# A change to a kernel

A Trainium2 kernel in Tile for eight cores. Each change is traced through the code before it is run; then its result is given, and at the end why.

## The inputs

From the reference program:

~~~python
kernel_name = 'mk_metaformer_d1_conv_nchw256_r4_0c400a'
_drawn_inputs = setup_float32
def setup_float32(seed: int=0):
    np.random.seed(seed)
    _w = jnp.asarray
    def _rec_inputs():
        import jax
        import jax.numpy as jnp
        _gk = jax.random.key(0)
        x = -0.0003957 + 1 * jax.random.normal(jax.random.fold_in(_gk, 1), (16, 64, 56, 56), jnp.float32)
        return x
    x = _rec_inputs()
    def _L0_conv_setup():
        import jax, jax.numpy as jnp
        import numpy as np
        B, C, H, W = (16, 64, 56, 56)
        K = 7
        G = 16
        RR = 4
        CR = C // RR
        EPS = 1e-05
        key = jax.random.key(0)
        ks = jax.random.split(key, 7)
        s1 = 1.0 / np.sqrt(C)
        s2 = 1.0 / np.sqrt(CR)
        return {'x': jax.random.normal(ks[0], (B, C, H, W), jnp.float32), 'w1': jax.random.uniform(ks[1], (CR, C), jnp.float32, -s1, s1), 'b1': jax.random.uniform(ks[2], (CR,), jnp.float32, -s1, s1), 'gamma': jnp.ones((CR,), jnp.float32), 'beta': jnp.zeros((CR,), jnp.float32), 'w2': jax.random.uniform(ks[3], (K * K * G, CR), jnp.float32, -s2, s2), 'b2': jax.random.uniform(ks[4], (K * K * G,), jnp.float32, -s2, s2)}
    _L0_conv_all = _L0_conv_setup()
    _L0_conv_in = {k: v for k, v in _L0_conv_all.items() if k in ('w1', 'b1', 'gamma', 'beta', 'w2', 'b2')}
    del _L0_conv_all
    def _L0_ffn_setup():
        import jax, jax.numpy as jnp
        import numpy as np
        TOP_K = 2
        key = jax.random.key(0)
        ks = jax.random.split(key, 4)
        B, L, D, H, E = (8, 1024, 64, 256, 8)
        s = 0.02
        return {'x': jax.random.normal(ks[0], (B, L, D), jnp.float32), 'Wg': jax.random.normal(ks[1], (D, E), jnp.float32) * s, 'bg': jnp.zeros((E,), jnp.float32), 'W1': jax.random.normal(ks[2], (E, D, H), jnp.float32) * s, 'b1': jnp.zeros((E, H), jnp.float32), 'W2': jax.random.normal(ks[3], (E, H, D), jnp.float32) * s, 'b2': jnp.zeros((E, D), jnp.float32)}
    _L0_ffn_all = _L0_ffn_setup()
    _L0_ffn_in = {k: v for k, v in _L0_ffn_all.items() if k in ('Wg', 'bg', 'W1', 'b1', 'W2', 'b2')}
    del _L0_ffn_all
    return {'x': x, 'L0_conv_w1': _L0_conv_in['w1'], 'L0_conv_b1': _L0_conv_in['b1'], 'L0_conv_gamma': _L0_conv_in['gamma'], 'L0_conv_beta': _L0_conv_in['beta'], 'L0_conv_w2': _L0_conv_in['w2'], 'L0_conv_b2': _L0_conv_in['b2'], 'L0_ffn_Wg': _L0_ffn_in['Wg'], 'L0_ffn_bg': _L0_ffn_in['bg'], 'L0_ffn_W1': _L0_ffn_in['W1'], 'L0_ffn_b1': _L0_ffn_in['b1'], 'L0_ffn_W2': _L0_ffn_in['W2'], 'L0_ffn_b2': _L0_ffn_in['b2']}
def setup_float32(seed=0):
    import zlib
    import numpy as np
    out = dict(_drawn_inputs(seed))
    spreads = {'L0_conv_gamma': (1.0, 0.2),
     'L0_conv_beta': (0.0, 0.1),
     'L0_ffn_bg': (0.0, 0.496),
     'L0_ffn_b1': (0.0, 0.8),
     'L0_ffn_b2': (0.0, 0.368)}
    factors = {'L0_conv_b1': 8.0, 'L0_ffn_Wg': 2.804, 'L0_ffn_W1': 8.0, 'L0_ffn_W2': 7.475}
    for name, (base, spread) in spreads.items():
        noise = np.random.default_rng([zlib.crc32(name.encode()), seed]).standard_normal(out[name].shape)
        drawn = base * np.exp(spread * noise) if base else spread * noise
        out[name] = jnp.asarray(drawn.astype(out[name].dtype))
    for name, factor in factors.items():
        out[name] = (out[name] * factor).astype(out[name].dtype)
    return out
def setup_inputs():
    return {k: jnp.asarray(v).astype(jnp.bfloat16) for k, v in setup_float32(0).items()}
~~~

## The kernel

This version passes the check below.

~~~python
import numpy as np
import concourse.bass as bass
import concourse.tile as tile
from concourse import mybir
BF = mybir.dt.bfloat16
F32 = mybir.dt.float32
HF = mybir.dt.float16
ACT = mybir.ActivationFunctionType
ALU = mybir.AluOpType
AX = mybir.AxisListType
H = W = 56
PX = H * W
NB = 7
TS = 448
STEPS = (4, 8, 8, 8, 8, 8, 8, 4)
NS = len(STEPS)
H0 = [sum(STEPS[:s]) for s in range(NS)]
KK = 17
M7 = 7 * KK
WP = 62
ROW = WP * 128
def input_shard_spec():
    return {"x": (("core_a", "core_b", "hbm"), None, None, None)}
def _consts():
    c = np.zeros((128, 128 + 128 + 64 + 7 + 7 * 91 + 2 * M7 + 16), np.float32)
    o = 0
    blk = np.eye(64) - 1.0 / 64
    c[0:64, 0:64] = blk
    c[64:128, 64:128] = blk
    o = 128
    c[:, o : o + 128] = np.eye(128)
    o = 256
    c[0:64, o : o + 64] = np.eye(64)
    c[64:128, o : o + 64] = np.eye(64)
    o = 320
    for w in range(7):
        c[w * KK : (w + 1) * KK, o + w] = 1.0
    o = 327
    for w in range(7):
        for i in range(7):
            for j in range(7):
                c[i * 7 + j, o + w * 91 + i * 13 + w + j] = 1.0
    o = 327 + 637
    for w in range(7):
        for k in range(KK):
            c[k, o + w * KK + k] = 1.0
    o = 327 + 637 + M7
    for p in range(112):
        h2, wc = divmod(p, 56)
        c[p, o + wc % 7 * KK : o + wc % 7 * KK + KK] = 1.0
        c[p, o + M7 + h2 * 8 + wc // 7] = 1.0
    sel = np.zeros((128, M7), np.float32)
    for w in range(7):
        for v in range(7):
            for k in range(KK):
                sel[w * KK + k, v * KK + k] = 1.0 / 56.0
    return c.astype(np.float16), sel
def kernel(tc: tile.TileContext, ins: dict, outs: list) -> None:
    nc = tc.nc
    x = ins["x"]
    out = outs[0]
    groups = [list(range(8))]
    cnp, selnp = _consts()
    cdram = nc.inline_tensor(cnp, name="k_consts")
    sdram = nc.inline_tensor(selnp, name="k_sel")
    zdram = nc.inline_tensor(np.zeros(8192, np.float16), name="k_zero")
    with (
        tc.tile_pool(name="const", bufs=1) as cp,
        tc.tile_pool(name="big", bufs=1) as bp,
        tc.tile_pool(name="work", bufs=2) as wp,
        tc.tile_pool(name="psum", bufs=1, space=bass.MemoryType.PSUM) as pp,
        tc.tile_pool(name="dram", bufs=1, space=bass.MemoryType.DRAM) as dp,
    ):
        with tc.manual_schedule(engines={mybir.EngineType.PE, mybir.EngineType.Activation, mybir.EngineType.DVE, mybir.EngineType.Pool, mybir.EngineType.SP}):
            V, S, G, P = nc.vector, nc.scalar, nc.gpsimd, nc.tensor
            x_sb = bp.tile([128, PX], BF, name="x_sb")
            xf = x[:, :, :, :].rearrange("i c h w -> (i c) (h w)")
            cst = cp.tile([128, cnp.shape[1]], HF, name="cst")
            S.dma_start(out=cst[:, 0:256], in_=cdram[:, 0:256])
            n = PX // 4
            for q in range(4):
                nc.sync.dma_start(out=x_sb[:, q * n : (q + 1) * n], in_=xf[:, q * n : (q + 1) * n])
            w1t = cp.tile([16, 64], BF, name="w1t")
            S.dma_start(out=w1t[:], in_=ins["L0_conv_w1"][:, :])
            eps_ln = cp.tile([128, 1], F32, name="eps_ln")
            V.memset(eps_ln[:], 1e-6)
            eps_bn = cp.tile([128, 1], F32, name="eps_bn")
            V.memset(eps_bn[:], 1e-5)
            warm = cp.tile([128, 1], F32, name="warm")
            S.activation(warm[:], eps_bn[:], ACT.Sqrt)
            w1m = cp.tile([16, 1], F32, name="w1m")
            w1c = cp.tile([16, 128], HF, name="w1c")
            zt = cp.tile([128, 384], HF, name="zt")
            V.memset(zt[:], 0.0)
            s_w2 = cp.tile([49, 16, KK], BF, name="s_w2")
            sel_f = cp.tile([128, M7], F32, name="sel_f")
            cen = cst[:, 0:128]
            idn = cst[:, 128:256]
            ii = cst[:, 256:320]
            sel7 = cst[:, 320:327]
            selw = cst[0:112, 327 + 637 + M7 : 327 + 637 + 2 * M7]
            msk16 = cst[0:112, 327 + 637 + 2 * M7 : 327 + 637 + 2 * M7 + 16]
            mhalf = cp.tile([128, 8], F32, name="mhalf")
            G.memset(mhalf[:], -0.5)
            wgh = cp.tile([128, 16], HF, name="wgh")
            wglo = cp.tile([128, 16], HF, name="wglo")
            G.memset(wgh[:], 0.0)
            G.memset(wglo[:], 0.0)
            b2bd = cp.tile([16, 128], BF, name="b2bd")
            G.memset(b2bd[:], 0.0)
            w1s = cp.tile([128, 2048], HF, name="w1s")
            w1p = cp.tile([128, 7 * 136], HF, name="w1p")
            V.memset(w1p[:], 0.0)
            tw = cp.tile([128, 16, 128], HF, name="tw")
            V.memset(tw[:], 0.0)
            gb = cp.tile([KK, 2], BF, name="gb")
            V.memset(gb[:, 0:1], 0.0)
            V.memset(gb[:, 1:2], 1.0)
            st = cp.tile([128, 2], F32, name="st")
            V.memset(st[:], 0.0)
            tnt = [cp.tile([128, 4, 2, 64], HF, name=f"tnt{v}") for v in range(2)]
            for v in range(2):
                V.memset(tnt[v][:, :, :, 63:64], 1.0)
            V.tensor_reduce(out=w1m[:], in_=w1t[:], axis=AX.X, op=ALU.add)
            V.tensor_scalar(out=w1m[:], in0=w1m[:], scalar1=1.0 / 64, scalar2=None, op0=ALU.mult)
            V.tensor_tensor(
                out=w1c[:].rearrange("k (i c) -> k i c", i=2), in0=w1t[:].unsqueeze(1).broadcast_to([16, 2, 64]),
                in1=w1m[:].unsqueeze(2).broadcast_to([16, 2, 64]), op=ALU.subtract,
            )
            imt = [bp.tile([128, 8 * 8 * 128], HF, name=f"im{v}") for v in range(2)]
            G.dma_start(out=s_w2[:, :, 0:16], in_=ins["L0_conv_w2"][:, :].rearrange("(t g) k -> t g k", g=16))
            G.dma_start(out=s_w2[:, :, 16:17], in_=ins["L0_conv_b2"][:].rearrange("(t g k) -> t g k", g=16, k=1))
            G.dma_start(out=cst[:, 256:], in_=cdram[:, 256:])
            w1l = cp.tile([128, 2048], BF, name="w1l")
            w1r = cp.tile([128, 2048], BF, name="w1r")
            fw1 = ins["L0_ffn_W1"]
            for i in range(2):
                G.dma_start(
                    out=w1l[64 * i : 64 * i + 64, :].rearrange("c (e h) -> c e h", e=8),
                    in_=fw1[:, :, :].rearrange("e c h -> c e h"),
                )
            last = fw1[:, 63, :]
            G.dma_start(
                out=w1r[:].rearrange("c (e h) -> c e h", e=8),
                in_=bass.AP(last.tensor, last.offset, [[0, 128], [64 * 256, 8], [1, 256]]),
            )
            img_t = dp.tile([WP, WP, 128], HF, name="img_t")
            for a in (0, 59):
                G.dma_start(
                    out=img_t[a : a + 3, :, :].rearrange("w h c -> (w h c)").rearrange("(p f) -> p f", p=128),
                    in_=zt[:, 0:186],
                )
                G.dma_start(out=img_t[3:59, a : a + 3, :].rearrange("w h c -> w (h c)"), in_=zt[0:56, :])
            G.dma_start(out=gb[0:16, 0:1], in_=ins["L0_conv_gamma"][:].rearrange("(k o) -> k o", o=1))
            G.dma_start(out=gb[0:16, 1:2], in_=ins["L0_conv_beta"][:].rearrange("(k o) -> k o", o=1))
            G.dma_start(out=sel_f[:], in_=sdram[:, :])
            wgl = cp.tile([128, 2, 8], BF, name="wgl")
            wgd = cp.tile([128, 8], F32, name="wgd")
            w2s = cp.tile([128, 16, 64], BF, name="w2s")
            G.tensor_tensor(out=w1s[:], in0=w1l[:], in1=w1r[:], op=ALU.subtract)
            xnt = bp.tile([112, 28, 128], HF, name="xnt")
            ss = wp.tile([112, 56], F32, name="ssx", bufs=1)
            sd = wp.tile([112, 56], F32, name="sdx", bufs=1)
            rs = wp.tile([112, 56], F32, name="rsx", bufs=1)
            def center(b, t):
                for j in range(4):
                    q = 4 * b + j
                    P.matmul(t[:112, j * 128 : (j + 1) * 128], x_sb[:, q * 112 : (q + 1) * 112], cen, start=True, stop=True)
                return t[:112, :]
            def hpair():
                t = pp.tile([128, 2, 512], F32, name="cx", tag="h", bufs=2)
                return [t[:, 0, :], t[:, 1, :]]
            def rstd(f):
                S.activation(sd[:, f], ss[:, f], ACT.Sqrt, bias=eps_ln[:112, :], scale=1.0 / 64)
                V.reciprocal(rs[:, f], sd[:, f])
            def normalize(b, t):
                V.tensor_tensor(
                    out=xnt[:, 4 * b : 4 * b + 4, :].rearrange("p j (i c) -> p (j i) c", i=2),
                    in0=t.rearrange("p (g c) -> p g c", c=64),
                    in1=rs[:, 8 * b : 8 * b + 8].unsqueeze(2).broadcast_to([112, 8, 64]),
                    op=ALU.mult,
                )
            def put_img(b0, b1, eng=nc.sync):
                for h2 in range(2):
                    eng.dma_start(
                        out=img_t[3:59, 3 + 8 * b0 + h2 : 3 + 8 * b1 + h2 - 1 : 2, :],
                        in_=xnt[56 * h2 : 56 * h2 + 56, 4 * b0 : 4 * b1, :],
                    )
            def load_im(s, engines=(nc.sync,)):
                rb, h0 = STEPS[s], H0[s]
                im = imt[s % 2]
                for wb in range(8):
                    src = img_t[7 * wb : 7 * wb + 13, h0 : h0 + rb + 6, :]
                    engines[wb % len(engines)].dma_start(
                        out=im[0:91, wb * rb * 128 : (wb + 1) * rb * 128],
                        in_=bass.AP(src.tensor, src.offset, [[128, 7], [ROW, 13], [1, rb * 128]]),
                    )
            for b0, nb, tag in ((0, 2, "h"), (2, 2, "h"), (4, 1, "y"), (5, 1, "y"), (6, 1, "w")):
                if nb == 2:
                    t = pp.tile([128, 2, 512], F32, name="cx", tag="h", bufs=2)
                else:
                    t = pp.tile([128, 1, 512], F32, name="cx1", tag=tag, bufs=2 if tag == "y" else 1)
                for v in range(nb):
                    center(b0 + v, t[:, v, :])
                sq = wp.tile([112, 2, 512], BF, name="sq", bufs=2)
                S.activation(sq[:, 0:nb, :], t[:112, 0:nb, :], ACT.Square)
                V.tensor_reduce(
                    out=ss[:, 8 * b0 : 8 * (b0 + nb)], in_=sq[:, 0:nb, :].rearrange("p b (g c) -> p (b g) c", c=64),
                    axis=AX.X, op=ALU.add,
                )
                if b0 == 0:
                    psw = pp.tile([128, 512], F32, name="psw", tag="m", bufs=1)
                    P.matmul(psw[:, 0:16], w1c[:], idn[0:16, 0:16], start=True, stop=True)
                    V.tensor_copy(
                        w1p[:].rearrange("p (w f) -> p w f", f=136)[:, :, 0:16],
                        psw[:, 0:16].unsqueeze(1).broadcast_to([128, 7, 16]),
                    )
                if b0 == 2:
                    rstd(slice(0, 16))
                    c2 = hpair()
                    t0 = center(0, c2[0])
                    t1 = center(1, c2[1])
                    normalize(0, t0)
                    put_img(0, 1)
            normalize(1, t1)
            put_img(1, 2)
            rstd(slice(16, 56))
            raw = [pp.tile([128, 512], F32, name=f"raw{i}", tag="y", bufs=2) for i in range(2)]
            for w in range(7):
                for i in range(2):
                    P.matmul(
                        raw[i][:M7, 0:TS], w1p[64 * i : 64 * i + 64, w * M7 : (w + 1) * M7],
                        x_sb[64 * i : 64 * i + 64, w : w + 447 * 7 + 1 : 7], start=w == 0, stop=w == 6,
                    )
            load_im(0)
            rexp, rrep, rr, rawsb = [], [], [], []
            for i in range(2):
                a = wp.tile([112, 28, 16], HF, name="rexp")
                V.tensor_tensor(
                    out=a[:], in0=rs[:, i:56:2].unsqueeze(2).broadcast_to([112, 28, 16]),
                    in1=msk16.unsqueeze(1).broadcast_to([112, 28, 16]), op=ALU.mult,
                )
                rexp.append(a)
            for i in range(2):
                a = cp.tile([128, TS], F32, name=f"rawsb{i}")
                S.copy(a[:M7, :], raw[i][:M7, 0:TS])
                rawsb.append(a)
                t = pp.tile([128, 512], F32, name="rrep", tag=("w", "m")[i], bufs=1)
                P.matmul(t[:M7, 0:TS], selw, rexp[i][:].rearrange("p q f -> p (q f)"), start=True, stop=True)
                rrep.append(t)
            for w in range(7):
                ps = pp.tile([128, 512], F32, name="ps_tw", tag="y", bufs=2)
                P.matmul(
                    ps[:91, 0 : 16 * KK], cst[0:49, 327 + w * 91 : 327 + (w + 1) * 91],
                    s_w2[:].rearrange("t g k -> t (g k)"), start=True, stop=True,
                )
                S.copy(tw[0:91, :, w * KK : (w + 1) * KK], ps[:91, 0 : 16 * KK].rearrange("p (g k) -> p g k", g=16))
            bns = cp.tile([128, 2, 6], F32, name="bns")
            for i in range(2):
                V.tensor_tensor(out=rawsb[i][:M7, :], in0=rawsb[i][:M7, :], in1=rrep[i][:M7, 0:TS], op=ALU.mult)
                V.bn_stats(bns[:M7, i, :], rawsb[i][:M7, :])
            mv = cp.tile([128, 2], F32, name="mv")
            V.bn_aggr(mv[:M7, :], bns[:M7, :, :])
            V.tensor_copy(st[:M7, 0:1], mv[:M7, 0:1])
            V.scalar_tensor_tensor(
                out=st[:M7, 1:2], in0=mv[:M7, 0:1], scalar=mv[:M7, 0:1], in1=mv[:M7, 1:2], op0=ALU.mult, op1=ALU.add
            )
            stall = cp.tile([128, 8, 2], F32, name="stall")
            with tc.collective(replica_groups=groups, shared_outs=[stall[:]], sems=1) as cc:
                (recv,) = cc.sems
                inc = cc.remote_dma_broadcast_einops(stall[:], st[:], remote_sem=recv, repeat="R p f -> S p R f")
                cc.wait_inc(recv, inc, acquire=[stall[:]])
            psg = pp.tile([128, 512], F32, name="ps_gb", tag="y", bufs=2)
            P.matmul(psg[:M7, 0:2], cst[0:KK, 327 + 637 : 327 + 637 + M7], gb[:], start=True, stop=True)
            gbr = cp.tile([128, 2], F32, name="gbr")
            V.tensor_copy(gbr[:M7, :], psg[:M7, 0:2])
            load_im(1, (nc.gpsimd, nc.sync))
            c2 = hpair()
            for b in (2, 3):
                normalize(b, center(b, c2[b % 2]))
            wg = ins["L0_ffn_Wg"]
            for i in range(2):
                G.dma_start(out=wgl[64 * i : 64 * i + 64, 0, :], in_=wg[:, :])
            wgrow = wg[63, :]
            G.dma_start(out=wgl[:, 1, :], in_=bass.AP(wgrow.tensor, wgrow.offset, [[0, 128], [1, 8]]))
            for i in range(2):
                G.dma_start(
                    out=w1s[64 * i + 63 : 64 * i + 64, :],
                    in_=ins["L0_ffn_b1"][:, :].rearrange("(o e) h -> o (e h)", o=1),
                )
            for i in range(2):
                G.dma_start(out=b2bd[8 * i : 8 * i + 8, 64 * i : 64 * i + 64], in_=ins["L0_ffn_b2"][:, :])
            for v in range(2):
                z = zdram[0:1]
                G.dma_start(out=imt[v][91:128, :], in_=bass.AP(z.tensor, z.offset, [[0, 37], [1, 8192]]))
            G.dma_start(out=w2s[:], in_=ins["L0_ffn_W2"][:, :, :].rearrange("e (a p) c -> p (e a) c", a=2))
            G.tensor_tensor(out=wgd[:], in0=wgl[:, 0, :], in1=wgl[:, 1, :], op=ALU.subtract)
            for i in range(2):
                p = slice(64 * i, 64 * i + 64)
                f = slice(8 * i, 8 * i + 8)
                G.tensor_copy(wgh[p, f], wgd[p, :])
                G.tensor_tensor(out=wglo[p, f], in0=wgd[p, :], in1=wgh[p, f], op=ALU.subtract)
            for i in range(2):
                G.dma_start(
                    out=wgh[64 * i + 63 : 64 * i + 64, 8 * i : 8 * i + 8],
                    in_=ins["L0_ffn_bg"][:].rearrange("(o e) -> o e", o=1),
                )
            psn = pp.tile([128, 512], F32, name="ps_st", tag="m", bufs=1)
            P.matmul(psn[:M7, 0:16], sel_f[:M7, :], stall[:M7].rearrange("p r f -> p (r f)"), start=True, stop=True)
            bnp = cp.tile([128, 8], F32, name="bnp")
            nv, sdb, rsd, sca, nms, shf = (bnp[:M7, j : j + 1] for j in range(6))
            tot = bnp[:M7, 6:8]
            V.tensor_reduce(out=tot, in_=psn[:M7, 0:16].rearrange("p (r f) -> p f r", f=2), axis=AX.X, op=ALU.add)
            V.scalar_tensor_tensor(out=nv, in0=tot[:, 0:1], scalar=tot[:, 0:1], in1=tot[:, 1:2], op0=ALU.mult, op1=ALU.subtract)
            V.tensor_scalar(out=nv, in0=nv, scalar1=0.0, scalar2=None, op0=ALU.min)
            S.activation(sdb, nv, ACT.Sqrt, bias=eps_bn[:M7, :], scale=-1.0)
            c2 = hpair()
            normalize(4, center(4, c2[0]))
            put_img(2, 5, S)
            V.reciprocal(rsd, sdb)
            V.tensor_tensor(out=sca, in0=gbr[:M7, 0:1], in1=rsd, op=ALU.mult)
            V.tensor_tensor(out=nms, in0=tot[:, 0:1], in1=sca, op=ALU.mult)
            V.tensor_tensor(out=shf, in0=gbr[:M7, 1:2], in1=nms, op=ALU.subtract)
            r_sb = bp.tile([128, 2, TS], F32, name="r_sb")
            for s0 in (0, 1, NS - 1):
                rb = STEPS[s0]
                n = NS - 2 if s0 == 1 else 1
                for i in range(2):
                    f = slice(8 * H0[s0], 8 * (H0[s0] + n * rb))
                    S.activation(
                        r_sb[:M7, i, f].rearrange("p (s w h) -> p s w h", w=8, h=rb),
                        rawsb[i][:M7, f].rearrange("p (s h w) -> p s w h", w=8, h=rb),
                        ACT.Relu, bias=shf, scale=sca,
                    )
            normalize(5, center(5, c2[1]))
            normalize(6, center(6, hpair()[0]))
            put_img(5, 7)
            S.activation(warm[:], eps_bn[:], ACT.Gelu)
            prods, x2s, tns, wts, wbcs, gtss, hss = {}, {}, {}, {}, {}, {}, {}
            def conv(s, j):
                rb = STEPS[s]
                if j == 0:
                    prods[s] = wp.tile([M7, 64, 128], HF, name="prod", bufs=2)
                nc_ = 64 // rb
                i, cb = divmod(j, rb)
                imv = imt[s % 2][:, 0 : 8 * rb * 128].rearrange("p (a c) -> p a c", c=128)
                rv = r_sb[:M7, i, 8 * H0[s] : 8 * (H0[s] + rb)]
                if s < 2:
                    if j % 2 == 1:
                        return
                    y = pp.tile([128, 2, 512], F32, name="yy", tag="h", bufs=2)
                    nb, kr = 2, 91
                else:
                    y = pp.tile([128, 1, 512], F32, name="y", tag="y", bufs=2)
                    nb, kr = 1, 128
                for v in range(nb):
                    yv = y[:, v, :].rearrange("p (a c) -> p a c", c=nc_)
                    for gi in range(nc_ // 4):
                        c0 = nc_ * (cb + v) + 4 * gi
                        P.matmul(
                            yv[:, :, 4 * gi : 4 * gi + 4], tw[0:kr, c0 // 4, :],
                            imv[0:kr, :, 64 * i + c0 : 64 * i + c0 + 4],
                            start=True, stop=True,
                        )
                c0 = 64 * i + nc_ * cb
                ov = prods[s][:, 0 : 8 * rb, c0 : c0 + nb * nc_].rearrange("p a (v c) -> p v a c", v=nb)
                in0 = y[:M7, :, :].rearrange("p v (a c) -> p v a c", c=nc_)
                in1 = rv.unsqueeze(1).unsqueeze(3).broadcast_to([M7, nb, 8 * rb, nc_])
                if (s, j) in ((1, 4), (1, 10)):
                    yt = wp.tile([M7, 2, 512], HF, name="yt", bufs=1)
                    S.copy(yt[:], y[:M7, :, :])
                    in0 = yt[:].rearrange("p v (a c) -> p v a c", c=nc_)
                    G.tensor_tensor(out=ov, in0=in0, in1=in1, op=ALU.mult)
                else:
                    V.tensor_tensor(out=ov, in0=in0, in1=in1, op=ALU.mult)
            chunks = {8: (0, 128, 256, 320), 4: (0, 96)}
            ln = {}
            def combine(s, part):
                rb = STEPS[s]
                if part == 0:
                    ln["px2"] = pp.tile([128, 512], F32, name="px2", tag="m", bufs=1)
                    P.matmul(ln["px2"][:, 0 : W * rb], idn, x_sb[:, W * H0[s] : W * (H0[s] + rb)], start=True, stop=False)
                px2 = ln["px2"]
                for wb in range(4 * part, 4 * part + 4):
                    for h in range(rb):
                        P.matmul(
                            px2[:, h * W + wb * 7 : h * W + wb * 7 + 7], prods[s][:, wb * rb + h, :], sel7[:M7, :],
                            start=False, stop=wb == 7 and h == rb - 1,
                        )
            def evac(on_dve, out, in_):
                if on_dve:
                    V.tensor_copy(out, in_)
                else:
                    S.copy(out, in_)
            def x2_copy(s):
                n = W * STEPS[s]
                x2s[s] = wp.tile([128, TS], HF, name="x2", bufs=4)
                evac(s == NS - 1, x2s[s][:, 0:n], ln["px2"][:, 0:n])
            def ln_center(s):
                pc = ln["pc"] = pp.tile([128, 512], F32, name="pc", tag="m", bufs=1)
                for j, o in enumerate(chunks[STEPS[s]]):
                    P.matmul(pc[:, j * 128 : (j + 1) * 128], x2s[s][:, o : o + 128], cen, start=True, stop=True)
            def ln_square(s):
                sq = ln["sq"] = wp.tile([128, 512], F32, name="sq2", bufs=1)
                n = 64 * STEPS[s]
                S.activation(sq[:, 0:n], ln["pc"][:, 0:n], ACT.Square)
            def ln_stats(s):
                ss = wp.tile([128, 8], F32, name="ss")
                n = STEPS[s]
                V.tensor_reduce(
                    out=ss[:, 0:n], in_=ln["sq"][:, 0 : 64 * n].rearrange("p (g c) -> p g c", c=64), axis=AX.X, op=ALU.add
                )
                ve = wp.tile([128, 8], F32, name="ve")
                V.tensor_scalar(out=ve[:, 0:n], in0=ss[:, 0:n], scalar1=1.0 / 64, scalar2=1e-5, op0=ALU.mult, op1=ALU.add)
                ln["rs"] = wp.tile([128, 8], F32, name="rs")
                G.tensor_tensor(out=ln["rs"][:, 0:n], in0=ve[:, 0:n], in1=mhalf[:, 0:n], op=ALU.pow)
            def ln_apply(s):
                tt = tnt[s % 2]
                n = STEPS[s]
                V.tensor_tensor(
                    out=tt[:].rearrange("p j i c -> p (j i) c")[:, 0:n, 0:63],
                    in0=ln["pc"][:].rearrange("p (g c) -> p g c", c=64)[:, 0:n, 0:63],
                    in1=ln["rs"][:, 0:n].unsqueeze(2).broadcast_to([128, n, 63]),
                    op=ALU.mult,
                )
            def ln_back(s):
                tt = tnt[s % 2]
                ptn = ln["ptn"] = pp.tile([128, 512], F32, name="ptn", tag="m", bufs=1)
                for j, o in enumerate(chunks[STEPS[s]]):
                    P.matmul(
                        ptn[:, o : o + 128], tt[:, j, :, :].rearrange("p i c -> p (i c)"), idn,
                        start=True, stop=True,
                    )
            def tn_copy(s):
                tns[s] = wp.tile([128, TS], HF, name="tn", bufs=2)
                n = W * STEPS[s]
                evac(s == NS - 1, tns[s][:, 0:n], ln["ptn"][:, 0:n])
            def gates_mm(s):
                pg = ln["pg"] = pp.tile([128, 512], F32, name="pg", tag="w", bufs=1)
                for j, o in enumerate(chunks[STEPS[s]]):
                    for v, wt in enumerate((wgh, wglo)):
                        P.matmul(
                            pg[:, j * 16 : (j + 1) * 16], tns[s][:, o : o + 128], wt[:],
                            start=v == 0, stop=v == 1,
                        )
            def gtile(s, name, dt=F32, e=8):
                return wp.tile([128, 8, e], dt, name=name)[:, 0 : STEPS[s], :]
            def gates_k(s):
                n = STEPS[s]
                g = ln["g"] = gtile(s, "g")
                V.tensor_copy(g, ln["pg"][:, 0 : 8 * n].rearrange("p (g e) -> p g e", e=8))
            def gates_a(s):
                n = STEPS[s]
                g = ln["g"]
                m1 = ln["m1"] = gtile(s, "m1", e=1)
                V.tensor_reduce(out=m1.rearrange("p g o -> p (g o)"), in_=g, axis=AX.X, op=ALU.max)
                msk = ln["msk"] = gtile(s, "msk")
                V.tensor_tensor(out=msk, in0=g, in1=m1.broadcast_to([128, n, 8]), op=ALU.is_equal)
            def gates_b(s):
                n = STEPS[s]
                g = ln["g"]
                g2 = gtile(s, "g2")
                V.scalar_tensor_tensor(out=g2, in0=ln["msk"], scalar=-1e30, in1=g, op0=ALU.mult, op1=ALU.add)
                m2 = ln["m2"] = gtile(s, "m2", e=1)
                V.tensor_reduce(out=m2.rearrange("p g o -> p (g o)"), in_=g2, axis=AX.X, op=ALU.max)
                sl = ln["sl"] = gtile(s, "sl")
                V.tensor_tensor(out=sl, in0=g, in1=m2.broadcast_to([128, n, 8]), op=ALU.is_ge)
                dm = ln["dm"] = gtile(s, "dm", e=1)
                G.tensor_tensor(out=dm, in0=ln["m1"], in1=m2, op=ALU.subtract)
            def gates_c(s):
                n = STEPS[s]
                th = gtile(s, "th", e=1)
                S.activation(th, ln["dm"], ACT.Tanh, scale=0.5)
                lo = gtile(s, "lo", e=1)
                G.tensor_scalar(out=lo, in0=th, scalar1=-0.5, scalar2=0.5, op0=ALU.mult, op1=ALU.add)
                msk, sl = ln["msk"], ln["sl"]
                G.tensor_tensor(out=msk, in0=msk, in1=th.broadcast_to([128, n, 8]), op=ALU.mult)
                G.tensor_tensor(out=sl, in0=sl, in1=lo.broadcast_to([128, n, 8]), op=ALU.mult)
                wd = ln["wd"] = gtile(s, "wd", HF)
                G.tensor_tensor(out=wd, in0=sl, in1=msk, op=ALU.add)
            def gates_t(s):
                pw = ln["pw"] = pp.tile([128, 512], F32, name="pw", tag="w" if s >= NS - 2 else "y", bufs=1 if s >= NS - 2 else 2)
                for j, o in enumerate(chunks[STEPS[s]]):
                    P.matmul(
                        pw[:16, o : o + 128], ln["wd"][:, 2 * j : 2 * j + 2, :].rearrange("p i e -> p (i e)"),
                        idn, start=True, stop=True,
                    )
            def gates_w(s):
                n = W * STEPS[s]
                wt = wts[s] = wp.tile([16, TS], HF, name="wt", bufs=4)
                evac(s >= NS - 2, wt[:, 0:n], ln["pw"][:16, 0:n])
                wdr = dp.tile([16, n], HF, name=f"wdr{s}")
                nc.sync.dma_start(out=wdr[:], in_=wt[:, 0:n])
                wbc = wbcs[s] = wp.tile([128, 4, 2, TS], HF, name="wbc", bufs=2)
                for i in range(2):
                    for par in range(2):
                        base = wdr[8 * i + par : 8 * i + par + 7, :]
                        nc.sync.dma_start(
                            out=wbc[64 * par : 64 * par + 64, :, i, 0:n],
                            in_=bass.AP(base.tensor, base.offset, [[0, 64], [2 * n, 4], [1, n]]),
                        )
            def up_mm(s, j):
                n = W * STEPS[s]
                m = TS // n
                ph = pp.tile([128, 2, 512], F32, name="ph", tag="h", bufs=2)
                for u in range(m):
                    c0 = (j * m + u) * 128
                    for i in range(2):
                        P.matmul(
                            ph[:, i, u * n : u * n + n], w1s[64 * i : 64 * i + 64, c0 : c0 + 128],
                            tns[s][64 * i : 64 * i + 64, 0:n], start=True, stop=True,
                        )
                hss[s, j] = ph
            def gelu(s, j):
                n = W * STEPS[s]
                m = TS // n
                hh = wp.tile([128, 2, TS], HF, name="hh", bufs=15)
                S.activation(hh[:], hss[s, j][:, :, 0:TS], ACT.Gelu)
                for u in range(m):
                    hss[s, j * m + u, "h"] = hh[:, :, u * n : u * n + n]
            def down(s, p, i):
                n = W * STEPS[s]
                if i == 0:
                    gtss[s, p] = wp.tile([128, 2, TS], HF, name="gt", bufs=6)
                elif n < TS:
                    return
                py = pp.tile([128, 512], F32, name="py", tag="y", bufs=2) if s >= NS - 3 else pp.tile([128, 512], F32, name="py", tag="w", bufs=1)
                ims_ = (i,) if n == TS else (0, 1)
                for v, im in enumerate(ims_):
                    for ch in range(2):
                        for par in range(2):
                            P.matmul(
                                py[64 * par : 64 * par + 64, v * n : v * n + n], w2s[:, (2 * p + par) * 2 + ch, :],
                                hss[s, 4 * p + 2 * par + ch, "h"][:, im, :], start=ch == 0, stop=ch == 1,
                            )
                V.tensor_tensor(
                    out=gtss[s, p][:, ims_[0] : ims_[-1] + 1, 0:n],
                    in0=py[:, 0:TS].rearrange("p (v n) -> p v n", n=n),
                    in1=wbcs[s][:, p, ims_[0] : ims_[-1] + 1, 0:n], op=ALU.mult,
                )
            def pair_sum(s, q):
                n = W * STEPS[s]
                a, b = gtss[s, 2 * q], gtss[s, 2 * q + 1]
                G.tensor_tensor(out=b[:, :, 0:n], in0=a[:, :, 0:n], in1=b[:, :, 0:n], op=ALU.add)
            evs = {}
            def acc(s, first, ps):
                n = W * STEPS[s]
                if first:
                    tag = "w" if s in (NS - 4, NS - 1) else "m"
                    pa = ln["pa", s] = pp.tile([128, 512], F32, name="pa", tag=tag, bufs=1)
                    P.matmul(pa[:, 0:n], idn, x2s[s][:, 0:n], start=True, stop=False)
                    P.matmul(pa[:, 0:n], b2bd[:], wts[s][:, 0:n], start=False, stop=False)
                pa = ln["pa", s]
                for p in ps:
                    for i in range(2):
                        P.matmul(pa[64 * i : 64 * i + 64, 0:n], ii, gtss[s, p][:, i, 0:n], start=False, stop=p == 3)
            def emit(s):
                n = W * STEPS[s]
                ot = wp.tile([128, TS], BF, name="ot", bufs=2)[:, 0:n]
                evac(s >= NS - 3, ot, ln["pa", s][:, 0:n])
                if s < NS - 2:
                    evt = wp.tile([128, 8 * TS], BF, name="ev", bufs=2)[:, 0 : 8 * n]
                else:
                    o = (s - NS + 2) * 8 * TS
                    evt = imt[0][:, o : o + 8 * n].bitcast(BF)
                ev = evs[s] = evt.rearrange("p (r f) -> p r f", f=n)
                with tc.collective(replica_groups=groups, shared_outs=[ev], sems=1) as cc:
                    (recv,) = cc.sems
                    inc = cc.remote_dma_broadcast_einops(ev, ot, remote_sem=recv, repeat="R p f -> S p R f")
                    cc.wait_inc(recv, inc, acquire=[ev])
            def store(s):
                nc.sync.dma_start(
                    out=out[:, :, H0[s] : H0[s] + STEPS[s], :].rearrange("(r i) c h w -> (i c) r (h w)", i=2), in_=evs[s]
                )
            ev_at = {}
            def at(g, ph, fn, *args):
                ev_at.setdefault((g, ph), []).append((fn, args))
            C, F, E = [], [], []
            g = 0
            for s in range(NS):
                C.append(g)
                g += STEPS[s]
                E.append(g)
            lnorm = dict(comb=((0, "b"), (1, "b")), x2=(1, "z"), cen=(2, "b"), sq=(2, "z"), st=(2, "z"), ap=(4, "z"), bk=(5, "y"), tn=(6, "m"), gm=(7, "b"), gk=(7, "e"), ga=(7, "e"), gb=(7, "z"), gc=(8, "m"), gt=(9, "b2"), gw=(9, "z"))
            lfast = dict(comb=((0, "z"), (0, "z")), x2=(0, "z"), cen=(1, "b"), sq=(1, "z"), st=(1, "z"), ap=(2, "z"), bk=(4, "b"), tn=(4, "m"), gm=(5, "b"), gk=(5, "e"), ga=(5, "z"), gb=(5, "z"), gc=(6, "m"), gt=(7, "b"), gw=(7, "e"))
            lsix = dict(lnorm, gt=(9, "a"), gw=(9, "e"))
            chain = dict(x2=x2_copy, cen=ln_center, sq=ln_square, st=ln_stats, ap=ln_apply, bk=ln_back, tn=tn_copy, gm=gates_mm, gk=gates_k, ga=gates_a, gb=gates_b, gc=gates_c, gt=gates_t, gw=gates_w)
            units = {}
            for s in range(NS):
                t, e = (lfast, E[s] + 2) if s == NS - 1 else (lsix if s == NS - 2 else lnorm, E[s])
                for part in range(2):
                    o, ph = t["comb"][part]
                    at(e + o, ph, combine, s, part)
                for k, fn in chain.items():
                    at(e + t[k][0], t[k][1], fn, s)
                f = E[s] + 8 if s < NS - 1 else E[s - 1] + 16
                F.append(f)
                nu = 2 * STEPS[s]
                per = 1 if s == 0 else 2
                for u in range(nu):
                    units.setdefault(f + u // per, []).append((s, u))
                for d in range(8):
                    if s < NS - 3:
                        gd = f + 5 + d
                    elif s == NS - 3:
                        gd = f + (5, 5, 6, 6, 7, 8, 9, 9)[d]
                    elif s == NS - 2:
                        gd = f + 5 + d // 2
                    else:
                        gd = f + 1 + d // 2
                    at(gd, "c", down, s, d // 2, d % 2)
                if s < NS - 2:
                    at(f + (9 if s < NS - 3 else 6), "z", pair_sum, s, 0)
                    at(f + (13 if s < NS - 3 else 9), "z", pair_sum, s, 1)
                if s < NS - 3:
                    ga = f + 15
                    at(ga, "y" if s == NS - 4 else "c", acc, s, True, (1, 3))
                    at(*((ga, "z") if s < NS - 4 else (ga + 1, "m")), emit, s)
                    at(ga + 5, "s", store, s)
                elif s == NS - 3:
                    at(f + 11, "y", acc, s, True, (1, 3))
                    at(f + 12, "z", emit, s)
                    at(f + 18, "s", store, s)
                elif s == NS - 2:
                    at(f + 8, "c", acc, s, True, (0, 1))
                    at(f + 9, "c", acc, s, False, (2, 3))
                    at(f + 9, "c", emit, s)
                    at(f + 14, "s", store, s)
                else:
                    at(f + 2, "y", acc, s, True, (0,))
                    at(f + 3, "y", acc, s, False, (1,))
                    at(f + 5, "c", acc, s, False, (2, 3))
                    at(f + 5, "c", emit, s)
                    at(f + 10, "s", store, s)
                for j in range(nu):
                    at(C[s] + j // 2, "k", conv, s, j)
                if s >= 2:
                    at(C[s - 1], "s", load_im, s)
            end = max(g for g, _ in ev_at)
            for g in range(end + 1):
                def run(ph):
                    for fn, args in ev_at.get((g, ph), ()):
                        fn(*args)
                for ph in ("a", "d", "k", "b", "b2", "e", "c", "s"):
                    run(ph)
                us = units.get(g, [])
                for n, u in enumerate(us):
                    if n == 1:
                        run("m")
                    gelu(*u)
                if len(us) < 2:
                    run("m")
                for u in units.get(g + 1, []):
                    up_mm(*u)
                run("y")
                run("z")
~~~

## The check

Each version is built for the chip and then run in the instruction-level simulator with its race detector on. The run must end, and the outputs must be finite and agree with the reference within bounds. A version can fail by a data race, a semaphore race, a deadlock, NaN or inf, wrong values, a read of memory that it has not written, or a refusal by the build. The simulator fills memory that was never written with NaN and refuses most reads of bytes that still belong to an earlier tile. Tile gives a tile its slot at its first write; tiles of one tag take their slots in the order in which the code first writes them, while other ready work may be reordered; a deadlock over slots is found when the kernel is built.

## Change 1, to the kernel above

~~~diff
--- before.py
+++ after.py
@@ -603,14 +603,14 @@
                     if s < NS - 3:
                         gd = f + 5 + d
                     elif s == NS - 3:
-                        gd = f + (5, 5, 6, 6, 7, 8, 9, 9)[d]
+                        gd = f + (5, 5, 6, 7, 8, 8, 9, 9)[d]
                     elif s == NS - 2:
                         gd = f + 5 + d // 2
                     else:
                         gd = f + 1 + d // 2
                     at(gd, "c", down, s, d // 2, d % 2)
                 if s < NS - 2:
-                    at(f + (9 if s < NS - 3 else 6), "z", pair_sum, s, 0)
+                    at(f + (9 if s < NS - 3 else 7), "z", pair_sum, s, 0)
                     at(f + (13 if s < NS - 3 else 9), "z", pair_sum, s, 1)
                 if s < NS - 3:
                     ga = f + 15
@@ -622,9 +622,9 @@
                     at(f + 12, "z", emit, s)
                     at(f + 18, "s", store, s)
                 elif s == NS - 2:
-                    at(f + 8, "c", acc, s, True, (0, 1))
-                    at(f + 9, "c", acc, s, False, (2, 3))
-                    at(f + 9, "c", emit, s)
+                    at(f + 8, "y", acc, s, True, (0, 1))
+                    at(f + 9, "y", acc, s, False, (2, 3))
+                    at(f + 9, "y", emit, s)
                     at(f + 14, "s", store, s)
                 else:
                     at(f + 2, "y", acc, s, True, (0,))
~~~

### Trace

1. Hunks in order.
 - The `down` grid for `s == NS - 3` goes from `(5, 5, 6, 6, 7, 8, 9, 9)` to `(5, 5, 6, 7, 8, 8, 9, 9)`. It touches PSUM tag "y", the `gt` and `hh` rings and `wbcs[5]`.
 - `pair_sum(5, 0)` goes from offset 6 to 7, same phase "z".
 - For `s == NS - 2`, both `acc` calls and `emit` go from phase "c" to "y" in the same steps. They touch PSUM tag "m", `ot`, `imt[0]` and one collective.

2. Numbers. `E` is 4, 12, 20, 28, 36, 44, 52, 56. `F` is 12, 20, 28, 36, 44, 52, 60, then `E[6] + 16` = 68. So s=5 has f=52, s=6 has f=60, s=7 has f=68. Within a step the order is a, d, k, b, b2, e, c, s, then gelu with m, `up_mm` of the next step, y, z.

3. Do the moved `down(5, …)` calls still follow their gelus? Units (5,u) run at 52+u//2, so p=0 is ready after 53, p=1 after 55, p=2 after 57, p=3 after 59. The new steps are p=0: 57, 57; p=1: 58, 59; p=2: 60, 60; p=3: 61, 61. All are later, and `wbcs[5]` is made at 44+9 = 53, phase "z".

4. Does a later read lose an `hh` slot? `bufs=15` with 16 tiles per step means gelus (6,0) to (6,14) together take the slots of (5,1) to (5,15). Step 60 takes (5,1) and (5,2), step 61 takes (5,3) and (5,4), step 62 (5,5) and (5,6), step 63 (5,7) and (5,8). Last readers: p=0 at 57, p=1 at 59, p=2 at 60 "c", p=3 at 61 "c". (5,12) is taken at 65. Every reader precedes its reuse in code order, so no slot wait points forward.

5. `pair_sum(5, 0)` needs `gtss[5, 0]` and `gtss[5, 1]`. The last half of p=1 is now written at 59 "c", and the call is at 59 "z", so moving only the `down` would have broken it, but both moved. `pair_sum(5, 1)` at 61 "z" follows p=3 at 61 "c". `acc(5)` at 63 "y" reads tiles 1 and 3 afterwards.

6. The `gt` ring, `bufs=6`, four tiles per step: (5,2) takes (4,0), last read by `pair_sum(4, 0)` at 53. (5,3) takes (4,2), last read by `pair_sum(4, 1)` at 57, and is written at 61. (6,2) at 67 and (6,3) at 68 take slots of tiles done by 63. Allocation order is unchanged.

7. Tag "y" with two slots: could the denser pair at 60 stall for ever? Each `py` is read by the V multiply in the same `down`. Conv of s=7 ends at 55, `gates_t(5)` is at 53, and `gates_t` of 6 and 7 uses "w". Nothing holds a slot across steps there.

8. `wbc`, two slots: wbc(7), written at 65 "e", reuses wbc(5), whose last reader is at 61. It closes with four steps to spare.

9. The `acc(6)` operands: tiles 0 and 1 come at 65 and 66, tile 2 at 67, tile 3 at 68 "c". The calls are at 68 "y" for (0, 1) and 69 "y" for (2, 3). List order at (69, "y") is acc, then emit, as inserted, so the copy follows the `stop=p == 3` matmuls.

10. Does later `acc(6)` collide with other users of its PSUM tile? s=6 uses tag "m". Before it come `ptn` of s=7 at 62 and `pa` of s=5, 63 "y" to 64 "z"; after 68 nobody allocates "m". `pa(7)` is on "w" at 70 "y". No other `start=True` matmul enters that bank meanwhile; the Trainium skill's PSUM page says such a start clears the bits of its whole bank on the quadrants it writes.

11. Readers of s=6 against reuse by s=7 `gt`: (7,2) at 71 takes (6,0), (7,3) at 72 takes (6,1). `acc(6, True, (0, 1))` at 68 "y" is earlier. The rings of `x2` and `wt`, four deep, have no later tile over s=6.

12. PE order now puts `up_mm` for 69 and 70 before the `acc` pieces. Those wait on "h" slots freed by gelus already earlier in code; gelu does not depend on `pa`. No cycle.

13. Emit order: emit(5) at 64, emit(6) at 69, emit(7) at 73 as before. `imt[0]` columns 0..3583 were last read by conv(6) at 51. `store(6)` at 74 "s" follows; `ot` alternation is unchanged.

14. Weighing: arithmetic and operand shapes are untouched, and every moved reader still has its writer ahead and its slot reuse behind. The riskiest access is `pair_sum(5, 0)`, closed by its move to `7`, phase "z", after `down` at 59 "c". The forecast is a pass.

Verdict before the run: it passes the check (chance of passing: 94 in 100).

### Result

The version passed the check.

## Why change 1 passed

A near version read memory that it had not written, or went out of bounds:

~~~text
concourse.bass_interp.WorkerFailure: Worker process crashed during simulation: 1 (exit code 1), 2 (exit code 1), 3 (exit code 1), 4 (exit code 1), 5 (exit code 1), 6 (exit code 1), 7 (exit code 1), 8 (exit code 1)
Worker 1 raised RuntimeError: Attempt to read data for sbuf tensor gt_2546 (id: 290) accessed memory that's potentially conflicting with
- gt_2118 (line 524, id: 241)
(The other workers' errors are in this exception's `raised`, and on stderr.)
~~~

From that version to this one:

~~~diff
--- before.py
+++ after.py
@@ -611,5 +611,5 @@
                     at(gd, "c", down, s, d // 2, d % 2)
                 if s < NS - 2:
-                    at(f + (9 if s < NS - 3 else 6), "z", pair_sum, s, 0)
+                    at(f + (9 if s < NS - 3 else 7), "z", pair_sum, s, 0)
                     at(f + (13 if s < NS - 3 else 9), "z", pair_sum, s, 1)
                 if s < NS - 3:
~~~

The delicate place is `pair_sum` for s=5. With f=52, the new tuple `(5, 5, 6, 7, 8, 8, 9, 9)` writes the two halves of `gtss[5, 1]` at steps 58 and 59, phase "c". The call `at(f + (9 if s < NS - 3 else 7), "z", pair_sum, s, 0)` reads them at 59, phase "z", after both.

The near version kept `else 6`. There `pair_sum(5, 0)` runs at 58 "z", when only half i=0 of that tile has been written, yet it reads `b[:, :, 0:n]`, both halves. The tile comes from the `gt` ring (`bufs=6`), so its slot still holds an earlier tile's bytes in the unwritten half. The message reports exactly such a read: `gt_2546` against `gt_2118`. Counting four tiles a step, (5,1) reuses the slot of (3,3), likely that pair. The deciding rule is the check's: most reads of bytes that still belong to an earlier tile are refused, and this read is one of them.

The moved `acc` pieces keep their writers ahead: (6,3) is written at 68 "c", and `acc` for (2, 3) runs at 69 "y", before `emit` in the same list.

On a chip. No chip run of this version is shown, and a pass in the simulator leaves that open.

The trace in hindsight. The forecast was right, and step 5 decided it: it placed the last half of p=1 at 59 "c", the call at 59 "z", and said that moving only the `down` would break it, which the near run confirms. Recounted, the grids, the `hh` reuse and the `acc` order hold. Step 7 is right about "the denser pair at 60": the old tuple placed one call at 60 and the new one places two, while step 58 goes from two calls to one. Its conclusion stands, since each `py` is read in its own `down`. The result settles the doubts about slot waits in steps 4, 7 and 12 as far as the build, which finds a deadlock over slots, and the simulator go.

To carry over. When a retimed schedule moves the calls that fill a tile in halves, check that every reader of the whole tile still comes, in step and phase order, after the last half.
